# A change to a kernel

A Trainium2 kernel in raw Bass. Each change is traced through the code before it is run; then its result is given, and at the end why.

## The inputs

From the reference program:

~~~python
kernel_name = 'mk_dlrm_tower_d1_rec_r8_1f33e9'
~~~

The reference program's inputs, by name, type and shape:

~~~text
dense_ctx: float32 [512, 16]
ids: int32 [512, 32]
tbl_0: float32 [1250, 16]
tbl_1: float32 [1250, 16]
tbl_2: float32 [1250, 16]
tbl_3: float32 [125000, 16]
tbl_4: float32 [1000, 16]
tbl_5: float32 [125000, 16]
tbl_6: float32 [1000, 16]
tbl_7: float32 [1000, 16]
tbl_8: float32 [1250, 16]
tbl_9: float32 [1000, 16]
tbl_10: float32 [1000, 16]
tbl_11: float32 [125000, 16]
tbl_12: float32 [12500, 16]
tbl_13: float32 [125000, 16]
tbl_14: float32 [1000, 16]
tbl_15: float32 [1000, 16]
tbl_16: float32 [12500, 16]
tbl_17: float32 [1250, 16]
tbl_18: float32 [1250, 16]
tbl_19: float32 [1250, 16]
tbl_20: float32 [1000, 16]
tbl_21: float32 [12500, 16]
tbl_22: float32 [12500, 16]
tbl_23: float32 [1250, 16]
tbl_24: float32 [125000, 16]
tbl_25: float32 [12500, 16]
tbl_26: float32 [125000, 16]
tbl_27: float32 [1250, 16]
tbl_28: float32 [1250, 16]
tbl_29: float32 [12500, 16]
tbl_30: float32 [1250, 16]
tbl_31: float32 [1250, 16]
W_top1: float32 [208, 512]
b_top1: float32 [512]
W_top2: float32 [512, 256]
b_top2: float32 [256]
W_top3: float32 [256, 1]
L0_rec_W0: float32 [32, 32, 64]
L0_rec_W1: float32 [32, 64, 64]
L0_rec_W2: float32 [32, 64, 64]
~~~

## The kernel

This version passes the check below. Parts that the changes do not touch are left out, as marked.

~~~python
from contextlib import ExitStack
import concourse.bass as bass
from concourse import mybir
F32 = mybir.dt.float32
I32 = mybir.dt.int32
ALU = mybir.AluOpType
ACT = mybir.ActivationFunctionType
AX_X = mybir.AxisListType.X
P = 128
BATCH, FIELDS, DIM, HID = 512, 32, 16, 64
CHUNK = 32
N = CHUNK * DIM
PAIR = 2 * N
PAIRS = BATCH // (2 * CHUNK)
STREAMS = 2
MREP = 4
HROWS = P // MREP
TILES = FIELDS // MREP
HHALF = HID // HROWS
L0TILES = FIELDS // 2 // MREP
QUART = 4
GATHERS = 2 * CHUNK // QUART
F_TOP1, F_TOP2 = 512, 256
BLOCKS = [(0, 0, N, 0, GATHERS // 2), (0, N, N, GATHERS // 2, GATHERS // 2)]
BLOCKS += [(pair, 0, PAIR, 0, GATHERS) for pair in range(1, PAIRS)]
LAST = len(BLOCKS) - 1
def stream(b):
    return BLOCKS[b][0] % STREAMS
def turn(b):
    return sum(1 for a in range(b) if stream(a) == stream(b))
BEGUN = [(0, 0), (1, 0), (0, 1), (1, 1), (2, 0), (0, 2), (1, 2), (2, 1),
         (0, 3), (2, 2), (0, 4), (1, 3), (1, 4), (2, 3),
         (0, 5), (2, 4), (0, 6), (1, 5), (1, 6), (2, 5),
         (0, 7), (2, 6), (0, 8), (1, 7), (1, 8), (2, 7), (2, 8)]
INSIDE = {(0, 1): 4, (0, 2): 2}
SPREAD = [(1, 0), (1, 1), (2, 0), (1, 2), (2, 1), (2, 2)]
POOL_TILES = {(1, 0): 0, (1, 1): 2, (2, 0): 1, (2, 1): 3, (1, 2): 3, (2, 2): 3, (1, 3): 3, (1, 4): 3,
              (2, 3): 3, (2, 4): 3, (1, 5): 3, (1, 6): 4, (2, 5): 4, (2, 6): 5, (1, 7): 4, (1, 8): 5,
              (2, 7): 5, (2, 8): 3}
FIRST_GATHERS = 2 * GATHERS
GATHERS_IN = {(1, 1): (8, 2), (2, 0): (5,), (1, 2): (8, 0, 4), (2, 1): (2, 2, 1), (0, 3): (2,),
# ... lines 42 to 44 left out
SPLIT = {8: (3, 3, 2), 7: (3, 2, 2), 6: (3, 3), 5: (3, 2), 4: (2, 2), 3: (3,), 2: (2,)}
SPLIT_LAST = (2, 2, 1)
VTILES = 9
PRING = 4
FRING = 3
RRING = 3
GRING = 4
IN_FLIGHT = 3
FIELDS_ORDER = [0, 1, 6, 2, 3, 7, 4, 5]
def vector_units(step):
    layer, b = step
    if layer == 0:
        if b < 2:
            return [(0, 0, 1), (0, 1, 1), (0, 2, 2), (0, L0TILES, 1)]
        return [(0, 0, L0TILES)]
    units = [(0, t, 2) for t in range(0, TILES, 2)] if step in ((1, 0), (1, 1)) else [(0, 0, 3), (0, 3, 3), (0, 6, 2)]
    t = 0
    for nt in SPLIT[TILES - POOL_TILES[step]] if step != BEGUN[-1] else SPLIT_LAST:
        units.append((1, t, nt))
        t += nt
    assert t == TILES - POOL_TILES[step]
    return units
def pool_units(step):
    layer, b = step
    if layer == 0:
        return [(0, L0TILES)] if b > 1 else []
    return [(1, t) for t in range(TILES - POOL_TILES[step], TILES)]
def tensor_units(step):
    v, p = len(vector_units(step)), len(pool_units(step))
    if step[0] == 0:
        return [("v", u) for u in range(v)] + [("p", u) for u in range(p)]
    order, done, tiles = [], 0, 0
    for u in range(v):
        order.append(("v", u))
        tiles += vector_units(step)[u][2]
        while done < p and tiles >= 3 + 2.5 * done and u < v - 1:
            order.append(("p", done))
            done += 1
        if u == v - 2:
            order += [("p", m) for m in range(done, p)]
    return order
def vector_program():
    program = []
    for step in BEGUN:
        mine = [(step, u) for u in range(len(vector_units(step)))]
        if step in INSIDE:
            at = next(i for i, (outer, u) in enumerate(program)
                      if outer == BEGUN[BEGUN.index(step) - 1] and u == INSIDE[step])
            program[at:at] = mine
        else:
            program += mine
    return program
def tensor_program():
    program = []
    for step in BEGUN:
        mine = [(step, who, u) for who, u in tensor_units(step)]
        if step in INSIDE:
            at = program.index((BEGUN[BEGUN.index(step) - 1], "v", INSIDE[step]))
            program[at:at] = mine
        else:
            program += mine
    for step in SPREAD:
        for g in range(HHALF):
            made = VECTOR[spread_after(step, g) - 1]
            at = program.index((made[0], "v", made[1])) + 1
            while program[at][1] == "spread":
                at += 1
            program.insert(at, (step, "spread", g))
    return program
VECTOR = vector_program()
def vectors_to(step):
    return max(i for i, (of, _) in enumerate(VECTOR) if of == step) + 1
def source(step):
    return step[0] - 1, step[1]
FACTORS = list(dict.fromkeys((step, vector_units(step)[u][0]) for step, u in VECTOR))
FACTOR_USED = [max(i for i, (step, u) in enumerate(VECTOR) if (step, vector_units(step)[u][0]) == entry) + 1
               for entry in FACTORS]
def factor_free(entry):
    e = FACTORS.index(entry)
    return FACTOR_USED[e - FRING] if e >= FRING else 0
def spread_after(step, g):
    return max(factor_free((step, g)), min(vectors_to(source(step)) + 1, VECTOR.index((step, 0))))
TENSOR = tensor_program()
ORDER = sorted(BEGUN, key=lambda step: max(i for i, (of, who, u) in enumerate(TENSOR) if of == step))
POOLS = [(step, u) for step in BEGUN for u in range(len(pool_units(step)))]
POOLS_USED = [(step, u) for step, who, u in TENSOR if who == "p"]
assert VECTOR == [(step, u) for step, who, u in TENSOR if who == "v"]
assert sorted(POOLS) == sorted(POOLS_USED)
def pools_to(step):
    return max([i + 1 for i, (of, _) in enumerate(POOLS) if of == step], default=0)
def pools_used_to(step):
    return max([i + 1 for i, (of, _) in enumerate(POOLS_USED) if of == step], default=0)
SPREADS = [(step, g) for step, who, g in TENSOR if who == "spread"]
COPIED = [step for step in BEGUN if step in SPREAD and pool_units(step)]
def places():
    at, out = 0, []
    for step, u in VECTOR:
        nt = vector_units(step)[u][2]
        if at + nt > VTILES:
            at = 0
        over = [j for j, (first, tiles, _) in enumerate(out) if first < at + nt and at < first + tiles]
        out.append((at, nt, over[-1] + 1 if over else 0))
        at += nt
    return out
PLACES = places()
PLANE = [entry for entry in POOLS if entry[0][0]]
PRODUCT_USED = [POOLS_USED.index(entry) + 1 for entry in PLANE]
COLUMNS = [0]
for _step, _u in VECTOR:
    COLUMNS.append(COLUMNS[-1] + vector_units(_step)[_u][2] * BLOCKS[_step[1]][2])
def sum_places():
    places, due = {}, list(ORDER)
    for i in range(len(VECTOR)):
        while due and vectors_to(due[0]) <= i + 1 and COLUMNS[i + 1] - COLUMNS[vectors_to(due[0])] >= 6 * PAIR:
            places.setdefault(i, []).append(due.pop(0))
    return places, due
SUMS_AFTER, SUMS_LAST = sum_places()
RELU_LAG, SPREAD_LAG, RELAY_LAG, OWN_LEAD = PAIR, PAIR, 9 * PAIR, 2 * PAIR
def scalar_program():
    due = []
    for step in BEGUN:
        due.append((COLUMNS[vectors_to(step)] + RELU_LAG, "relu", step, 0))
        for g in range(HHALF if step[0] else 1):
            free = COLUMNS[factor_free((step, g))]
            if step in SPREAD:
                if step in COPIED and g == 1:
                    due.append((COLUMNS[spread_after(step, g)] + SPREAD_LAG, "copy", step, g))
            elif step[0]:
# ... lines 173 to 177 left out
SCALAR = scalar_program()
PUT = [(step, g) for what, step, g in SCALAR if what == "put"]
assert [step for what, step, g in SCALAR if what == "relu"] == ORDER
assert [step for what, step, g in SCALAR if what == "copy"] == COPIED
def cin_dlrm(nc, table, ids, first_row, unit, w0a, w0b, w0c, w1, w2, wt1, bt1, wt2, bt2, wt3, dense, out):
    with ExitStack() as ctx:
        def sb(name, shape, dt=F32):
            return ctx.enter_context(nc.sbuf_tensor(name, shape, dt))
        def ps(name, shape):
            return ctx.enter_context(nc.psum_tensor(name, shape, F32))
        def sem(name):
            return ctx.enter_context(nc.semaphore(name))
        fields_dram = [nc.dram_tensor(f"fields{b}", (2 * FIELDS, block[2]), F32).ap()
# ... lines 191 to 193 left out
        index = sb("index", [P, PAIRS * GATHERS], I32)
        gathered = sb("gathered", [P, GRING, GATHERS, DIM])
        own = [sb(f"own{s}", [P, PAIR]) for s in range(STREAMS)]
        rotated = [sb(f"rotated{s}", [P, L0TILES, PAIR]) for s in range(STREAMS)]
        opposite = [sb(f"opposite{s}", [P, 2, PAIR // QUART]) for s in range(STREAMS)]
        fields = [sb(f"fields_sb{s}", [P, TILES, PAIR]) for s in range(STREAMS)]
        hidden = [sb(f"hidden{s}", [P, HHALF, PAIR]) for s in range(STREAMS)]
        relu_out = [sb(f"relu_out{n}", [P, N]) for n in range(RRING)]
        vz = sb("vz", [P, VTILES, PAIR])
        pz = sb("pz", [P, PRING, PAIR])
        oz = sb("oz", [P, PAIR // QUART])
        unit_sb = sb("unit_sb", [P, P])
        w0a_sb = sb("w0a_sb", [P, L0TILES * HID])
        w0b_sb = sb("w0b_sb", [P, L0TILES * HID])
        w0c_sb = sb("w0c_sb", [P, MREP, HID])
        w_sb = [sb("w0_sb", [P, L0TILES, HID]),
                sb("w1_sb", [P, HHALF * TILES, HID]), sb("w2_sb", [P, HHALF * TILES, HID])]
        feats = [sb(f"feats{layer}", [P, PAIRS, CHUNK]) for layer in range(3)]
# ... lines 212 to 226 left out
        rows_in = [sem(f"rows_in{b}") for b in range(len(BLOCKS))]
        scratch_in = [[sem(f"scratch_in{s}_{c}") for c in range(2)] for s in range(STREAMS)]
        own_in = [sem(f"own_in{s}") for s in range(STREAMS)]
        rotated_in = [[sem(f"rotated_in{s}_{t}") for t in range(L0TILES)] for s in range(STREAMS)]
        opposite_in = [sem(f"opposite_in{s}") for s in range(STREAMS)]
        fields_in = [[sem(f"fields_in{s}_{t}") for t in range(TILES)] for s in range(STREAMS)]
        w0_in, w0_ready, w1_in, w2_in = sem("w0_in"), sem("w0_ready"), sem("w1_in"), sem("w2_in")
        unit_in = sem("unit_in")
        top_in, stack01_in, stack2_in = sem("top_in"), sem("stack01_in"), sem("stack2_in")
        factor_put, factor_spread, hidden_copied = sem("factor_put"), sem("factor_spread"), sem("hidden_copied")
        vz_ready, vz_used = sem("vz_ready"), sem("vz_used")
        pz_ready, pz_used = sem("pz_ready"), sem("pz_used")
# ... lines 239 to 243 left out
        def factor_of(step, g):
            half = BLOCKS[step[1]][2] // 2
            return factor[FACTORS.index((step, g)) % FRING][:, :, 0:half]
        def acc_of(step, ab):
            return acc[ab * HID:(ab + 1) * HID, ORDER.index(step) % 2, 0:BLOCKS[step[1]][2] // 2]
        def relu_of(step):
            return relu_out[ORDER.index(step) % RRING][:, 0:BLOCKS[step[1]][2] // 2]
        def hidden_of(step, g):
            _, col, cols, _, _ = BLOCKS[step[1]]
            return hidden[stream(step[1])][:, g, col:col + cols]
        def landed(b):
            return 16 * (turn(b) + 1)
        def relay_count(step):
            return 32 * sum(1 for of in BEGUN[:BEGUN.index(step) + 1] if of not in SPREAD and of[0]
                            and stream(of[1]) == stream(step[1]))
        def top1_bank(m):
            return factor[m // 2][:, m % 2, :]
        def top2_bank(m):
            return factor[2][:, m, :]
        block = ctx.enter_context(nc.Block())
        @block.sync
        def _(sp):
            sp.dma_start(ids_sb[:, :], ids).then_inc(ids_in, 16)
            sp.dma_start(first_sb[:, :], first_row).then_inc(ids_in, 16)
            sp.dma_start(w0a_sb[:, :], w0a).then_inc(w0_in, 16)
            sp.dma_start(w0b_sb[:, :], w0b).then_inc(w0_in, 16)
            sp.dma_start(w0c_sb[:, :, :], w0c).then_inc(w0_in, 16)
            sp.dma_start(unit_sb[:, :], unit).then_inc(unit_in, 16)
            sp.dma_start(w_sb[1][:, :, :], w1).then_inc(w1_in, 16)
            sp.dma_start(w_sb[2][:, :, :], w2).then_inc(w2_in, 16)
            sp.dma_start(wt3_sb[:, :], wt3).then_inc(top_in, 16)
            sp.dma_start(bt1_sb[:, :], bt1).then_inc(top_in, 16)
            sp.dma_start(bt2_sb[:, :], bt2).then_inc(top_in, 16)
            def scratch(b):
                pair, _, _, first, rows = BLOCKS[b]
                sp.wait_ge(rows_in[b], 16 * rows)
                for c in range(2):
                    copy = fields_dram[b][c * FIELDS:(c + 1) * FIELDS, :]
                    sp.dma_start(copy.rearrange("m (q x) -> (m q) x", q=QUART),
                                 gathered[:, pair % GRING, first:first + rows, :].rearrange("p b d -> p (b d)")) \
                      .then_inc(scratch_in[stream(b)][c], 16)
            def layer0_operands(b):
                _, col, cols, _, _ = BLOCKS[b]
                span, s = fields_dram[b], stream(b)
                sp.wait_ge(scratch_in[s][0], landed(b))
                if b > 2:
                    before = (0, max(a for a in range(b) if stream(a) == s))
                    sp.wait_ge(vz_ready, vectors_to(before))
                    sp.wait_ge(factor_put, PUT.index((before, 0)) + 1)
                    sp.wait_ge(pz_ready, pools_to(before))
                sp.dma_start(own[s][:, col:col + cols],
                             span[0:FIELDS, None, :].broadcast_to([FIELDS, MREP, cols])).then_inc(own_in[s], 16)
                sp.wait_ge(scratch_in[s][1], landed(b))
                quarter = cols // QUART
                both = bass.AP(span.tensor, span.offset, [[quarter, P], [FIELDS // 2 * cols, 2], [1, quarter]])
                sp.dma_start(opposite[s][:, :, col // QUART:col // QUART + quarter], both) \
                  .then_inc(opposite_in[s], 16)
                sent = [own_in[s], opposite_in[s]]
                for t in range(L0TILES):
                    turned = bass.AP(span.tensor, span.offset + MREP * t * cols,
                                     [[cols, FIELDS], [cols, MREP], [1, cols]])
                    if len(sent) >= IN_FLIGHT:
                        sp.wait_ge(sent[-IN_FLIGHT], landed(b))
                    sp.dma_start(rotated[s][:, t, col:col + cols], turned).then_inc(rotated_in[s][t], 16)
                    sent.append(rotated_in[s][t])
            def field_tiles(b, first=0, end=TILES):
                _, col, cols, _, _ = BLOCKS[b]
                span, s = fields_dram[b], stream(b)
                if b > 2 and first == 0:
                    before = (2, max(a for a in range(b) if stream(a) == s))
                    sp.wait_ge(vz_ready, vectors_to(before))
                    sp.wait_ge(pz_ready, pools_to(before))
                for k in range(first, end):
                    t = FIELDS_ORDER[k]
                    each = bass.AP(span.tensor, span.offset + MREP * t * cols,
                                   [[0, HROWS], [cols, MREP], [1, cols]])
                    if k >= IN_FLIGHT:
                        sp.wait_ge(fields_in[s][FIELDS_ORDER[k - IN_FLIGHT]], landed(b))
                    sp.dma_start(fields[s][:, t, col:col + cols], each).then_inc(fields_in[s][t], 16)
            for b in range(2):
                scratch(b)
                layer0_operands(b)
                field_tiles(b)
            scratch(2)
            layer0_operands(2)
# ... lines 329 to 354 left out
        def _(pool):
            def gather(i):
                pair, j = divmod(i, GATHERS)
                b = next(b for b, (of, _, _, first, rows) in enumerate(BLOCKS)
                         if of == pair and first <= j < first + rows)
                if j == 0 and pair >= GRING:
                    before = max(a for a in range(len(BLOCKS)) if BLOCKS[a][0] == pair - GRING)
                    for c in range(2):
                        pool.wait_ge(scratch_in[stream(before)][c], landed(before))
                nc.gpsimd.indirect_dma_start(
                    gathered[:, pair % GRING, j, :], None, table,
                    bass.IndirectOffsetOnAxis(ap=index[:, i:i + 1], axis=0)).then_inc(rows_in[b], 16)
            def opposite_product(step):
                _, col, cols, _, _ = BLOCKS[step[1]]
                s, quarter = stream(step[1]), cols // QUART
                at = slice(col // QUART, col // QUART + quarter)
                pool.wait_ge(opposite_in[s], landed(step[1]))
                if step[1] > 2:
                    pool.wait_ge(pz_used, pools_used_to((0, step[1] - 1)))
                nc.gpsimd.tensor_tensor(oz[:, 0:quarter], opposite[s][:, 0, at], opposite[s][:, 1, at],
                                        ALU.mult).then_inc(pz_ready, 1)
            def product(step, u):
                _, col, cols, _, _ = BLOCKS[step[1]]
                s = stream(step[1])
                g, t = pool_units(step)[u]
                if step[0] == 1:
                    pool.wait_ge(fields_in[s][t], landed(step[1]))
                if u == 0 and step in SPREAD:
                    pool.wait_ge(hidden_copied, COPIED.index(step) + 1)
                elif u == 0:
                    pool.wait_ge(relayed[s][g], relay_count(step))
                at = PLANE.index((step, u))
                if at >= PRING:
                    pool.wait_ge(pz_used, PRODUCT_USED[at - PRING])
                nc.gpsimd.tensor_tensor(pz[:, at % PRING, 0:cols], fields[s][:, t, col:col + cols],
                                        hidden_of(step, g), ALU.mult).then_inc(pz_ready, 1)
            pool.wait_ge(ids_in, 32)
            nc.gpsimd.tensor_tensor(index[:, :], ids_sb[:, :], first_sb[:, :].broadcast_to([P, PAIRS * GATHERS]),
                                    ALU.add).then_inc(index_ready, 1)
            pool.wait_ge(index_ready, 1)
            for i in range(FIRST_GATHERS):
                gather(i)
            sent = FIRST_GATHERS
            for step, u in POOLS:
                if step in GATHERS_IN:
                    for i in range(sent, sent + GATHERS_IN[step][u]):
                        gather(i)
                    sent += GATHERS_IN[step][u]
                if step[0] == 0:
                    opposite_product(step)
                else:
                    product(step, u)
            assert sent == PAIRS * GATHERS, sent
        @block.vector
        def _(dve):
            dve.wait_ge(w0_in, 48)
            nc.vector.tensor_tensor(w_sb[0][:, :, :].rearrange("p t k -> p (t k)"), w0a_sb[:, :], w0b_sb[:, :],
                                    ALU.add).then_inc(w0_ready, 1)
            def product(i):
                step, u = VECTOR[i]
                layer, b = step
                _, col, cols, _, _ = BLOCKS[b]
                s = stream(b)
                g, t, nt = vector_units(step)[u]
                at, _, free = PLACES[i]
                if free:
                    dve.wait_ge(vz_used, free)
                if layer == 0 and t == L0TILES:
                    quarter = cols // QUART
                    part = slice(col // QUART, col // QUART + quarter)
                    dve.wait_ge(opposite_in[s], landed(b))
                    nc.vector.tensor_tensor(vz[:, at, 0:quarter], opposite[s][:, 0, part], opposite[s][:, 1, part],
                                            ALU.mult).then_inc(vz_ready, 1)
                    return
                if step in SPREAD:
                    dve.wait_ge(factor_spread, SPREADS.index((step, g)) + 1)
                    if g == 1 and step in COPIED:
                        dve.wait_ge(hidden_copied, COPIED.index(step) + 1)
                else:
                    dve.wait_ge(factor_put, PUT.index((step, g)) + 1)
                for tile in range(t, t + nt):
                    if layer == 0:
                        dve.wait_ge(rotated_in[s][tile], landed(b))
                    elif layer == 1 and g == 0:
                        dve.wait_ge(fields_in[s][tile], landed(b))
                src = fields[s] if layer else rotated[s]
                half = cols // 2
                nc.vector.tensor_tensor(vz[:, at:at + nt, 0:cols].rearrange("p t (a n) -> p t a n", n=half),
                                        src[:, t:t + nt, col:col + cols].rearrange("p t (a n) -> p t a n", n=half),
                                        factor_of(step, g)[:, None, :, :].broadcast_to([P, nt, 2, half]),
                                        ALU.mult).then_inc(vz_ready, 1)
            def dim_sums(step):
                layer, b = step
                pair, col, cols, _, _ = BLOCKS[b]
                first, count = col // DIM // 2, cols // DIM // 2
                dve.wait_ge(relu_done, ORDER.index(step) + 1)
                nc.vector.tensor_reduce(feats[layer][:, pair, first:first + count],
                                        relu_of(step).rearrange("p (b d) -> p b d", d=DIM),
                                        op=ALU.add, axis=AX_X).then_inc(sums_done, 1)
            for i in range(len(VECTOR)):
                product(i)
                for done in SUMS_AFTER.get(i, []):
                    dim_sums(done)
            for done in SUMS_LAST:
                dim_sums(done)
        @block.scalar
        def _(act):
            def put_factor(step, g):
                _, col, cols, _, _ = BLOCKS[step[1]]
                s = stream(step[1])
                if factor_free((step, g)):
                    act.wait_ge(vz_ready, factor_free((step, g)))
                if step[0] == 0:
                    act.wait_ge(own_in[s], landed(step[1]))
                    src = own[s][:, col:col + cols]
                else:
                    act.wait_ge(relayed[s][g], relay_count(step))
                    src = hidden_of(step, g)
                nc.scalar.activation(factor_of(step, g), src.rearrange("p (a n) -> p a n", a=2),
                                     ACT.Copy).then_inc(factor_put, 1)
            def copy_hidden(step, g):
                act.wait_ge(factor_spread, SPREADS.index((step, g)) + 1)
                before = source(step)
                if pool_units(before):
                    act.wait_ge(pz_ready, pools_to(before))
                nc.scalar.activation(hidden_of(step, g).rearrange("p (a n) -> p a n", a=2), factor_of(step, g),
                                     ACT.Copy).then_inc(hidden_copied, 1)
            def relu(step):
                n = ORDER.index(step)
# ... lines 484 to 496 left out
            def relay(step):
                _, col, cols, _, _ = BLOCKS[step[1]]
                s = stream(step[1])
                act.wait_ge(relu_done, ORDER.index(step) + 1)
                for g in range(HHALF):
                    for ab in range(2):
                        row, at = ab * HID + g * HROWS, col + ab * cols // 2
                        act.dma_start(hidden[s][:, g, at:at + cols // 2],
                                      relu_of(step)[row:row + HROWS, None, :]
                                      .broadcast_to([HROWS, MREP, cols // 2])).then_inc(relayed[s][g], 16)
            for what, step, g in SCALAR:
                if what == "put":
                    put_factor(step, g)
                elif what == "copy":
                    copy_hidden(step, g)
                else:
                    relu(step)
                    if step[0] < 2 and (step[0] + 1, step[1]) not in SPREAD:
                        relay(step)
            act.wait_ge(top_in, 112)
            for m in range(F_TOP1 // P):
                act.wait_ge(top1_ps, m + 1)
                nc.scalar.activation(top1[:, m, :], top1_bank(m),
                                     ACT.Relu, bias=bt1_sb[:, m:m + 1]).then_inc(top1_done, 1)
# ... lines 521 to 533 left out
        def _(pe):
            def spread(step, g):
                before, half = source(step), BLOCKS[step[1]][2] // 2
                pe.wait_ge(relu_done, ORDER.index(before) + 1)
                if factor_free((step, g)):
                    pe.wait_ge(vz_ready, factor_free((step, g)))
                for ab in range(2):
                    row = ab * HID + g * HROWS
                    last = nc.tensor.matmul(factor_of(step, g)[:, ab, :], unit_sb[row:row + HROWS, :],
                                            relu_of(before)[row:row + HROWS, :], start=True, stop=True)
                last.then_inc(factor_spread, 1)
            def contract(step, who, u, start, stop):
                layer, b = step
                cols = BLOCKS[b][2]
                half, quarter = cols // 2, cols // QUART
                if start and ORDER.index(step) >= 2:
                    pe.wait_ge(relu_done, ORDER.index(step) - 1)
                if who == "v":
                    g, t, nt = vector_units(step)[u]
                    i = VECTOR.index((step, u))
                    pe.wait_ge(vz_ready, i + 1)
                    at = PLACES[i][0]
                    pieces = [(g * TILES + t + j, vz[:, at + j, 0:cols]) for j in range(nt)]
                    quarters = vz[:, at, 0:quarter]
                else:
                    g, t = pool_units(step)[u]
                    pe.wait_ge(pz_ready, POOLS.index((step, u)) + 1)
                    pieces = [(g * TILES + t, pz[:, PLANE.index((step, u)) % PRING, 0:cols])] if layer else []
                    quarters = oz[:, 0:quarter]
                if layer == 0 and t == L0TILES:
                    pieces = []
                    for q in (0, 2, 1, 3):
                        part = slice(q % 2 * quarter, (q % 2 + 1) * quarter)
                        last = nc.tensor.matmul(acc_of(step, q // 2)[:, part], w0c_sb[:, q, :], quarters,
                                                start=False, stop=q % 2 == 1)
                for j, (kt, z) in enumerate(pieces):
                    for ab in range(2):
                        last = nc.tensor.matmul(acc_of(step, ab), w_sb[layer][:, kt, :],
                                                z[:, ab * half:(ab + 1) * half],
                                                start=start and j == 0, stop=stop and j == len(pieces) - 1)
                last.then_inc(vz_used if who == "v" else pz_used, 1)
            pe.wait_ge(w0_ready, 1)
            pe.wait_ge(w1_in, 16)
            pe.wait_ge(w2_in, 16)
            pe.wait_ge(unit_in, 16)
            for at, (step, who, u) in enumerate(TENSOR):
                if who == "spread":
                    spread(step, u)
                else:
                    mine = [k for k, item in enumerate(TENSOR) if item[0] == step and item[1] != "spread"]
                    contract(step, who, u, at == mine[0], at == mine[-1])
            pe.wait_ge(top_in, 112)
            pe.wait_ge(stack01_in, 64)
            pe.wait_ge(vz_ready, len(VECTOR))
            for m in range(F_TOP1 // P):
                nc.tensor.matmul(top1_bank(m), wt1_sb[:, m * P:(m + 1) * P], stack01, start=True, stop=False)
# ... lines 590 to 605 left out
def kernel(**inputs):
# ... lines 607 to 610 left out
    first = np.cumsum([0] + [t.shape[0] for t in tables[:-1]])
    table = np.concatenate([np.asarray(t) for t in tables], axis=0)
    ids = np.array(inputs["ids"]).reshape(PAIRS, QUART, GATHERS, FIELDS)
    ids[0] = ids[0].reshape(2, 2, 2, GATHERS // 2, FIELDS).transpose(0, 2, 1, 3, 4).reshape(ids[0].shape)
    ids = np.ascontiguousarray(ids.transpose(3, 1, 0, 2).reshape(P, PAIRS * GATHERS))
    first_row = np.ascontiguousarray(np.repeat(first.astype(np.int32), QUART)[:, None])
    w0 = np.asarray(inputs["L0_rec_W0"])
    w0a = np.zeros((FIELDS, MREP, L0TILES, HID), w0.dtype)
    w0b = np.zeros((FIELDS, MREP, L0TILES, HID), w0.dtype)
    h = np.arange(FIELDS)
    for r in range(FIELDS // 2):
        w0a[:, r % MREP, r // MREP] = w0[h, (h + r) % FIELDS]
        if r:
            w0b[:, r % MREP, r // MREP] = w0[(h + r) % FIELDS, h]
    w0c = np.zeros((FIELDS, MREP, MREP, HID), w0.dtype)
    for i in range(MREP):
        w0c[:, i, i] = w0[h, (h + FIELDS // 2) % FIELDS]
    unit = np.zeros((HHALF * 2, HROWS, HROWS, MREP), np.float32)
    unit[:, np.arange(HROWS), np.arange(HROWS)] = 1
    def upper(w):
        w = np.asarray(w).reshape(TILES, MREP, HHALF, HROWS, HID).transpose(3, 1, 2, 0, 4)
        return np.ascontiguousarray(w.reshape(P, HHALF * TILES, HID))
    def columns(v, tiles):
        return np.ascontiguousarray(np.asarray(v).reshape(tiles, P).T)
    dense = np.asarray(inputs["dense_ctx"]).reshape(PAIRS, 2, CHUNK, DIM).transpose(3, 1, 0, 2)
    arrays = {
        "table": table, "ids": ids, "first_row": first_row, "unit": unit.reshape(P, P),
        "w0a": w0a.reshape(P, -1), "w0b": w0b.reshape(P, -1),
        "w0c": w0c.reshape(P, MREP, HID),
        "w1": upper(inputs["L0_rec_W1"]), "w2": upper(inputs["L0_rec_W2"]),
        "wt1": np.asarray(inputs["W_top1"]), "bt1": columns(inputs["b_top1"], F_TOP1 // P),
        "wt2": np.asarray(inputs["W_top2"]), "bt2": columns(inputs["b_top2"], F_TOP2 // P),
# ... lines 643 to 647 left out
    args = [nc.dram_tensor(k, v.shape, mybir.dt.from_np(v.dtype), kind="ExternalInput").ap()
            for k, v in arrays.items()]
    out = nc.dram_tensor("out_y", (BATCH, 1), F32, kind="ExternalOutput").ap()
# ... lines 651 to 654 left out
~~~

## The check

Each version is built for the chip and then run in the instruction-level simulator with its race detector on. The run must end, and the outputs must be finite and agree with the reference within bounds. A version can fail by a data race, a semaphore race, a deadlock, NaN or inf, wrong values, a read of memory that it has not written, or a refusal by the build. The simulator fills memory that was never written with NaN and refuses most reads of bytes that still belong to an earlier tile. The race detector takes semaphore waits and drains, with what follows from them, as order. Queue order serves between TensorE's matmuls and transposes, except in the row-tile case below; on another engine it does not order a compute instruction's write after an earlier compute instruction's read, whatever the distance. It also counts as data races, when nothing orders them, two engines on one PSUM bank and 32-partition quadrant, reads included; two matmuls from different row tiles of one tiling mode into one bank and quadrant; and two Pool instructions in which different Q7 cores both read or both write the same 16 partitions, the cores being counted from each operand's start partition. A wait on an engine's compute instruction covers its earlier compute instructions. Most reads of SBUF or PSUM bytes last written under another tensor's name are refused, padding included.

## Change 1, to the kernel above

~~~diff
--- before.py
+++ after.py
@@ -33,6 +33,7 @@
          (0, 5), (2, 4), (0, 6), (1, 5), (1, 6), (2, 5),
          (0, 7), (2, 6), (0, 8), (1, 7), (1, 8), (2, 7), (2, 8)]
 INSIDE = {(0, 1): 4, (0, 2): 2}
+DIRECT = (0, 1)
 SPREAD = [(1, 0), (1, 1), (2, 0), (1, 2), (2, 1), (2, 2)]
 POOL_TILES = {(1, 0): 0, (1, 1): 2, (2, 0): 1, (2, 1): 3, (1, 2): 3, (2, 2): 3, (1, 3): 3, (1, 4): 3,
               (2, 3): 3, (2, 4): 3, (1, 5): 3, (1, 6): 4, (2, 5): 4, (2, 6): 5, (1, 7): 4, (1, 8): 5,
@@ -54,8 +55,8 @@
 def vector_units(step):
     layer, b = step
     if layer == 0:
-        if b < 2:
-            return [(0, 0, 1), (0, 1, 1), (0, 2, 2), (0, L0TILES, 1)]
+        if b in DIRECT:
+            return [(0, t, 1) for t in range(L0TILES + 1)]
         return [(0, 0, L0TILES)]
     units = [(0, t, 2) for t in range(0, TILES, 2)] if step in ((1, 0), (1, 1)) else [(0, 0, 3), (0, 3, 3), (0, 6, 2)]
     t = 0
@@ -67,7 +68,7 @@
 def pool_units(step):
     layer, b = step
     if layer == 0:
-        return [(0, L0TILES)] if b > 1 else []
+        return [(0, L0TILES)] if b not in DIRECT else []
     return [(1, t) for t in range(TILES - POOL_TILES[step], TILES)]
 def tensor_units(step):
     v, p = len(vector_units(step)), len(pool_units(step))
@@ -103,10 +104,11 @@
             program[at:at] = mine
         else:
             program += mine
-    for step in SPREAD:
-        for g in range(HHALF):
-            made = VECTOR[spread_after(step, g) - 1]
-            at = program.index((made[0], "v", made[1])) + 1
+    for step, g in FACTORS:
+        if step in SPREAD or spread_from_gathered(step):
+            after = spread_after(step, g)
+            made = VECTOR[after - 1]
+            at = program.index((made[0], "v", made[1])) + 1 if after else 0
             while program[at][1] == "spread":
                 at += 1
             program.insert(at, (step, "spread", g))
@@ -116,13 +118,29 @@
     return max(i for i, (of, _) in enumerate(VECTOR) if of == step) + 1
 def source(step):
     return step[0] - 1, step[1]
-FACTORS = list(dict.fromkeys((step, vector_units(step)[u][0]) for step, u in VECTOR))
-FACTOR_USED = [max(i for i, (step, u) in enumerate(VECTOR) if (step, vector_units(step)[u][0]) == entry) + 1
+def spread_from_gathered(step):
+    return step[0] == 0 and step[1] in DIRECT
+OWN = L0TILES + 1
+def factor_entry(step, u):
+    g, t, _ = vector_units(step)[u]
+    return step, t if spread_from_gathered(step) else g
+def factor_entries():
+    entries = []
+    for step, u in VECTOR:
+        if u == 0 and spread_from_gathered(step):
+            entries.append((step, OWN))
+        entries.append(factor_entry(step, u))
+    return list(dict.fromkeys(entries))
+FACTORS = factor_entries()
+FACTOR_USED = [max(i for i, (step, u) in enumerate(VECTOR)
+                   if factor_entry(step, u) == entry or entry == (step, OWN) and u == 0) + 1
                for entry in FACTORS]
 def factor_free(entry):
     e = FACTORS.index(entry)
     return FACTOR_USED[e - FRING] if e >= FRING else 0
 def spread_after(step, g):
+    if spread_from_gathered(step):
+        return max(factor_free((step, g)), max(0, VECTOR.index((step, 0)) - 2))
     return max(factor_free((step, g)), min(vectors_to(source(step)) + 1, VECTOR.index((step, 0))))
 TENSOR = tensor_program()
 ORDER = sorted(BEGUN, key=lambda step: max(i for i, (of, who, u) in enumerate(TENSOR) if of == step))
@@ -135,6 +153,7 @@
 def pools_used_to(step):
     return max([i + 1 for i, (of, _) in enumerate(POOLS_USED) if of == step], default=0)
 SPREADS = [(step, g) for step, who, g in TENSOR if who == "spread"]
+SPREAD_WAVES = [(step, g) for step, g in SPREADS if spread_from_gathered(step) and g != L0TILES]
 COPIED = [step for step in BEGUN if step in SPREAD and pool_units(step)]
 def places():
     at, out = 0, []
@@ -166,7 +185,9 @@
         due.append((COLUMNS[vectors_to(step)] + RELU_LAG, "relu", step, 0))
         for g in range(HHALF if step[0] else 1):
             free = COLUMNS[factor_free((step, g))]
-            if step in SPREAD:
+            if spread_from_gathered(step):
+                due.append((COLUMNS[spread_after(step, OWN)], "own", step, 0))
+            elif step in SPREAD:
                 if step in COPIED and g == 1:
                     due.append((COLUMNS[spread_after(step, g)] + SPREAD_LAG, "copy", step, g))
             elif step[0]:
@@ -179,7 +200,7 @@
 PUT = [(step, g) for what, step, g in SCALAR if what == "put"]
 assert [step for what, step, g in SCALAR if what == "relu"] == ORDER
 assert [step for what, step, g in SCALAR if what == "copy"] == COPIED
-def cin_dlrm(nc, table, ids, first_row, unit, w0a, w0b, w0c, w1, w2, wt1, bt1, wt2, bt2, wt3, dense, out):
+def cin_dlrm(nc, table, ids, first_row, unit, turned, across, w0a, w0b, w0c, w1, w2, wt1, bt1, wt2, bt2, wt3, dense, out):
     with ExitStack() as ctx:
         def sb(name, shape, dt=F32):
             return ctx.enter_context(nc.sbuf_tensor(name, shape, dt))
@@ -195,7 +216,7 @@
         gathered = sb("gathered", [P, GRING, GATHERS, DIM])
         own = [sb(f"own{s}", [P, PAIR]) for s in range(STREAMS)]
         rotated = [sb(f"rotated{s}", [P, L0TILES, PAIR]) for s in range(STREAMS)]
-        opposite = [sb(f"opposite{s}", [P, 2, PAIR // QUART]) for s in range(STREAMS)]
+        opposite = [sb(f"opposite{s}", [P, PAIR // QUART]) for s in range(STREAMS)]
         fields = [sb(f"fields_sb{s}", [P, TILES, PAIR]) for s in range(STREAMS)]
         hidden = [sb(f"hidden{s}", [P, HHALF, PAIR]) for s in range(STREAMS)]
         relu_out = [sb(f"relu_out{n}", [P, N]) for n in range(RRING)]
@@ -203,9 +224,11 @@
         pz = sb("pz", [P, PRING, PAIR])
         oz = sb("oz", [P, PAIR // QUART])
         unit_sb = sb("unit_sb", [P, P])
+        turned_sb = sb("turned_sb", [P, L0TILES, P])
+        across_sb = sb("across_sb", [P, P])
         w0a_sb = sb("w0a_sb", [P, L0TILES * HID])
         w0b_sb = sb("w0b_sb", [P, L0TILES * HID])
-        w0c_sb = sb("w0c_sb", [P, MREP, HID])
+        w0c_sb = sb("w0c_sb", [P, QUART, HID])
         w_sb = [sb("w0_sb", [P, L0TILES, HID]),
                 sb("w1_sb", [P, HHALF * TILES, HID]), sb("w2_sb", [P, HHALF * TILES, HID])]
         feats = [sb(f"feats{layer}", [P, PAIRS, CHUNK]) for layer in range(3)]
@@ -232,6 +255,7 @@
         fields_in = [[sem(f"fields_in{s}_{t}") for t in range(TILES)] for s in range(STREAMS)]
         w0_in, w0_ready, w1_in, w2_in = sem("w0_in"), sem("w0_ready"), sem("w1_in"), sem("w2_in")
         unit_in = sem("unit_in")
+        wave_done, own_copied = sem("wave_done"), sem("own_copied")
         top_in, stack01_in, stack2_in = sem("top_in"), sem("stack01_in"), sem("stack2_in")
         factor_put, factor_spread, hidden_copied = sem("factor_put"), sem("factor_spread"), sem("hidden_copied")
         vz_ready, vz_used = sem("vz_ready"), sem("vz_used")
@@ -251,6 +275,11 @@
         def hidden_of(step, g):
             _, col, cols, _, _ = BLOCKS[step[1]]
             return hidden[stream(step[1])][:, g, col:col + cols]
+        def quarter_rows(b):
+            pair, _, _, first, rows = BLOCKS[b]
+            return gathered[:, pair % GRING, first:first + rows, :].rearrange("p b d -> p (b d)")
+        def operands_in(b):
+            return 16 * sum(1 for a in range(b + 1) if a not in DIRECT and stream(a) == stream(b))
         def landed(b):
             return 16 * (turn(b) + 1)
         def relay_count(step):
@@ -265,10 +294,12 @@
         def _(sp):
             sp.dma_start(ids_sb[:, :], ids).then_inc(ids_in, 16)
             sp.dma_start(first_sb[:, :], first_row).then_inc(ids_in, 16)
+            sp.dma_start(unit_sb[:, :], unit).then_inc(unit_in, 16)
+            sp.dma_start(turned_sb[:, :, :], turned).then_inc(unit_in, 16)
+            sp.dma_start(across_sb[:, :], across).then_inc(unit_in, 16)
             sp.dma_start(w0a_sb[:, :], w0a).then_inc(w0_in, 16)
             sp.dma_start(w0b_sb[:, :], w0b).then_inc(w0_in, 16)
             sp.dma_start(w0c_sb[:, :, :], w0c).then_inc(w0_in, 16)
-            sp.dma_start(unit_sb[:, :], unit).then_inc(unit_in, 16)
             sp.dma_start(w_sb[1][:, :, :], w1).then_inc(w1_in, 16)
             sp.dma_start(w_sb[2][:, :, :], w2).then_inc(w2_in, 16)
             sp.dma_start(wt3_sb[:, :], wt3).then_inc(top_in, 16)
@@ -279,8 +310,8 @@
                 sp.wait_ge(rows_in[b], 16 * rows)
                 for c in range(2):
                     copy = fields_dram[b][c * FIELDS:(c + 1) * FIELDS, :]
-                    sp.dma_start(copy.rearrange("m (q x) -> (m q) x", q=QUART),
-                                 gathered[:, pair % GRING, first:first + rows, :].rearrange("p b d -> p (b d)")) \
+                    sp.dma_start(copy.rearrange("m (q x) -> q m x", q=QUART),
+                                 quarter_rows(b)) \
                       .then_inc(scratch_in[stream(b)][c], 16)
             def layer0_operands(b):
                 _, col, cols, _, _ = BLOCKS[b]
@@ -289,21 +320,22 @@
                 if b > 2:
                     before = (0, max(a for a in range(b) if stream(a) == s))
                     sp.wait_ge(vz_ready, vectors_to(before))
-                    sp.wait_ge(factor_put, PUT.index((before, 0)) + 1)
-                    sp.wait_ge(pz_ready, pools_to(before))
+                    if before[1] not in DIRECT:
+                        sp.wait_ge(factor_put, PUT.index((before, 0)) + 1)
+                        sp.wait_ge(pz_ready, pools_to(before))
                 sp.dma_start(own[s][:, col:col + cols],
                              span[0:FIELDS, None, :].broadcast_to([FIELDS, MREP, cols])).then_inc(own_in[s], 16)
                 sp.wait_ge(scratch_in[s][1], landed(b))
                 quarter = cols // QUART
-                both = bass.AP(span.tensor, span.offset, [[quarter, P], [FIELDS // 2 * cols, 2], [1, quarter]])
-                sp.dma_start(opposite[s][:, :, col // QUART:col // QUART + quarter], both) \
-                  .then_inc(opposite_in[s], 16)
+                far = bass.AP(span.tensor, span.offset + FIELDS // 2 * cols,
+                              [[quarter, QUART], [cols, FIELDS], [1, quarter]])
+                sp.dma_start(opposite[s][:, :], far).then_inc(opposite_in[s], 16)
                 sent = [own_in[s], opposite_in[s]]
                 for t in range(L0TILES):
                     turned = bass.AP(span.tensor, span.offset + MREP * t * cols,
                                      [[cols, FIELDS], [cols, MREP], [1, cols]])
                     if len(sent) >= IN_FLIGHT:
-                        sp.wait_ge(sent[-IN_FLIGHT], landed(b))
+                        sp.wait_ge(sent[-IN_FLIGHT], operands_in(b))
                     sp.dma_start(rotated[s][:, t, col:col + cols], turned).then_inc(rotated_in[s][t], 16)
                     sent.append(rotated_in[s][t])
             def field_tiles(b, first=0, end=TILES):
@@ -320,9 +352,8 @@
                     if k >= IN_FLIGHT:
                         sp.wait_ge(fields_in[s][FIELDS_ORDER[k - IN_FLIGHT]], landed(b))
                     sp.dma_start(fields[s][:, t, col:col + cols], each).then_inc(fields_in[s][t], 16)
-            for b in range(2):
+            for b in DIRECT:
                 scratch(b)
-                layer0_operands(b)
                 field_tiles(b)
             scratch(2)
             layer0_operands(2)
@@ -361,17 +392,20 @@
                     before = max(a for a in range(len(BLOCKS)) if BLOCKS[a][0] == pair - GRING)
                     for c in range(2):
                         pool.wait_ge(scratch_in[stream(before)][c], landed(before))
+                    if before in DIRECT:
+                        pool.wait_ge(vz_ready, vectors_to((0, before)))
+                    else:
+                        pool.wait_ge(pz_ready, pools_to((0, before)))
                 nc.gpsimd.indirect_dma_start(
                     gathered[:, pair % GRING, j, :], None, table,
                     bass.IndirectOffsetOnAxis(ap=index[:, i:i + 1], axis=0)).then_inc(rows_in[b], 16)
             def opposite_product(step):
                 _, col, cols, _, _ = BLOCKS[step[1]]
                 s, quarter = stream(step[1]), cols // QUART
-                at = slice(col // QUART, col // QUART + quarter)
-                pool.wait_ge(opposite_in[s], landed(step[1]))
+                pool.wait_ge(opposite_in[s], operands_in(step[1]))
                 if step[1] > 2:
                     pool.wait_ge(pz_used, pools_used_to((0, step[1] - 1)))
-                nc.gpsimd.tensor_tensor(oz[:, 0:quarter], opposite[s][:, 0, at], opposite[s][:, 1, at],
+                nc.gpsimd.tensor_tensor(oz[:, 0:quarter], quarter_rows(step[1]), opposite[s][:, :],
                                         ALU.mult).then_inc(pz_ready, 1)
             def product(step, u):
                 _, col, cols, _, _ = BLOCKS[step[1]]
@@ -419,12 +453,8 @@
                 at, _, free = PLACES[i]
                 if free:
                     dve.wait_ge(vz_used, free)
-                if layer == 0 and t == L0TILES:
-                    quarter = cols // QUART
-                    part = slice(col // QUART, col // QUART + quarter)
-                    dve.wait_ge(opposite_in[s], landed(b))
-                    nc.vector.tensor_tensor(vz[:, at, 0:quarter], opposite[s][:, 0, part], opposite[s][:, 1, part],
-                                            ALU.mult).then_inc(vz_ready, 1)
+                if spread_from_gathered(step):
+                    direct_product(step, t, at)
                     return
                 if step in SPREAD:
                     dve.wait_ge(factor_spread, SPREADS.index((step, g)) + 1)
@@ -434,7 +464,7 @@
                     dve.wait_ge(factor_put, PUT.index((step, g)) + 1)
                 for tile in range(t, t + nt):
                     if layer == 0:
-                        dve.wait_ge(rotated_in[s][tile], landed(b))
+                        dve.wait_ge(rotated_in[s][tile], operands_in(b))
                     elif layer == 1 and g == 0:
                         dve.wait_ge(fields_in[s][tile], landed(b))
                 src = fields[s] if layer else rotated[s]
@@ -443,6 +473,18 @@
                                         src[:, t:t + nt, col:col + cols].rearrange("p t (a n) -> p t a n", n=half),
                                         factor_of(step, g)[:, None, :, :].broadcast_to([P, nt, 2, half]),
                                         ALU.mult).then_inc(vz_ready, 1)
+            def direct_product(step, t, at):
+                _, col, cols, _, _ = BLOCKS[step[1]]
+                half, quarter = cols // 2, cols // QUART
+                dve.wait_ge(factor_spread, SPREADS.index((step, t)) + 1)
+                if t == L0TILES:
+                    nc.vector.tensor_tensor(vz[:, at, 0:quarter], quarter_rows(step[1]),
+                                            factor_of(step, t)[:, 0, 0:quarter], ALU.mult).then_inc(vz_ready, 1)
+                    return
+                dve.wait_ge(own_copied, DIRECT.index(step[1]) + 1)
+                nc.vector.tensor_tensor(vz[:, at, 0:cols].rearrange("p (a n) -> p a n", n=half),
+                                        own[stream(step[1])][:, col:col + cols].rearrange("p (a n) -> p a n", n=half),
+                                        factor_of(step, t), ALU.mult).then_inc(vz_ready, 1)
             def dim_sums(step):
                 layer, b = step
                 pair, col, cols, _, _ = BLOCKS[b]
@@ -465,13 +507,18 @@
                 if factor_free((step, g)):
                     act.wait_ge(vz_ready, factor_free((step, g)))
                 if step[0] == 0:
-                    act.wait_ge(own_in[s], landed(step[1]))
+                    act.wait_ge(own_in[s], operands_in(step[1]))
                     src = own[s][:, col:col + cols]
                 else:
                     act.wait_ge(relayed[s][g], relay_count(step))
                     src = hidden_of(step, g)
                 nc.scalar.activation(factor_of(step, g), src.rearrange("p (a n) -> p a n", a=2),
                                      ACT.Copy).then_inc(factor_put, 1)
+            def copy_own(step):
+                _, col, cols, _, _ = BLOCKS[step[1]]
+                act.wait_ge(factor_spread, SPREADS.index((step, OWN)) + 1)
+                nc.scalar.activation(own[stream(step[1])][:, col:col + cols].rearrange("p (a n) -> p a n", a=2),
+                                     factor_of(step, OWN), ACT.Copy).then_inc(own_copied, 1)
             def copy_hidden(step, g):
                 act.wait_ge(factor_spread, SPREADS.index((step, g)) + 1)
                 before = source(step)
@@ -507,6 +554,8 @@
             for what, step, g in SCALAR:
                 if what == "put":
                     put_factor(step, g)
+                elif what == "own":
+                    copy_own(step)
                 elif what == "copy":
                     copy_hidden(step, g)
                 else:
@@ -542,6 +591,26 @@
                     last = nc.tensor.matmul(factor_of(step, g)[:, ab, :], unit_sb[row:row + HROWS, :],
                                             relu_of(before)[row:row + HROWS, :], start=True, stop=True)
                 last.then_inc(factor_spread, 1)
+            def spread_gathered(step, g):
+                b = step[1]
+                rows, quarter = quarter_rows(b), BLOCKS[b][2] // QUART
+                if factor_free((step, g)):
+                    pe.wait_ge(vz_ready, factor_free((step, g)))
+                if g == L0TILES:
+                    nc.tensor.matmul(factor_of(step, g)[:, 0, 0:quarter], across_sb[:, :], rows,
+                                     start=True, stop=True).then_inc(factor_spread, 1)
+                    return
+                pe.wait_ge(rows_in[b], 16 * BLOCKS[b][4])
+                for wave in range(2):
+                    if wave:
+                        pe.wait_ge(wave_done, SPREAD_WAVES.index((step, g)) + 1)
+                    for ab in range(2):
+                        q = 2 * ab + wave
+                        row = slice(q * FIELDS, (q + 1) * FIELDS)
+                        by = unit_sb[row, :] if g == OWN else turned_sb[row, g, :]
+                        last = nc.tensor.matmul(factor_of(step, g)[:, ab, wave * quarter:(wave + 1) * quarter],
+                                                by, rows[row, :], start=True, stop=True)
+                    last.then_inc(factor_spread if wave else wave_done, 1)
             def contract(step, who, u, start, stop):
                 layer, b = step
                 cols = BLOCKS[b][2]
@@ -572,12 +641,14 @@
                                                 z[:, ab * half:(ab + 1) * half],
                                                 start=start and j == 0, stop=stop and j == len(pieces) - 1)
                 last.then_inc(vz_used if who == "v" else pz_used, 1)
+            pe.wait_ge(unit_in, 48)
             pe.wait_ge(w0_ready, 1)
             pe.wait_ge(w1_in, 16)
             pe.wait_ge(w2_in, 16)
-            pe.wait_ge(unit_in, 16)
             for at, (step, who, u) in enumerate(TENSOR):
-                if who == "spread":
+                if who == "spread" and spread_from_gathered(step):
+                    spread_gathered(step, u)
+                elif who == "spread":
                     spread(step, u)
                 else:
                     mine = [k for k, item in enumerate(TENSOR) if item[0] == step and item[1] != "spread"]
@@ -612,8 +683,8 @@
     table = np.concatenate([np.asarray(t) for t in tables], axis=0)
     ids = np.array(inputs["ids"]).reshape(PAIRS, QUART, GATHERS, FIELDS)
     ids[0] = ids[0].reshape(2, 2, 2, GATHERS // 2, FIELDS).transpose(0, 2, 1, 3, 4).reshape(ids[0].shape)
-    ids = np.ascontiguousarray(ids.transpose(3, 1, 0, 2).reshape(P, PAIRS * GATHERS))
-    first_row = np.ascontiguousarray(np.repeat(first.astype(np.int32), QUART)[:, None])
+    ids = np.ascontiguousarray(ids.transpose(1, 3, 0, 2).reshape(P, PAIRS * GATHERS))
+    first_row = np.ascontiguousarray(np.tile(first.astype(np.int32), QUART)[:, None])
     w0 = np.asarray(inputs["L0_rec_W0"])
     w0a = np.zeros((FIELDS, MREP, L0TILES, HID), w0.dtype)
     w0b = np.zeros((FIELDS, MREP, L0TILES, HID), w0.dtype)
@@ -622,11 +693,17 @@
         w0a[:, r % MREP, r // MREP] = w0[h, (h + r) % FIELDS]
         if r:
             w0b[:, r % MREP, r // MREP] = w0[(h + r) % FIELDS, h]
-    w0c = np.zeros((FIELDS, MREP, MREP, HID), w0.dtype)
-    for i in range(MREP):
-        w0c[:, i, i] = w0[h, (h + FIELDS // 2) % FIELDS]
+    w0c = np.zeros((QUART, FIELDS, QUART, HID), w0.dtype)
+    for i in range(QUART):
+        w0c[i, :, i] = w0[h, (h + FIELDS // 2) % FIELDS]
     unit = np.zeros((HHALF * 2, HROWS, HROWS, MREP), np.float32)
     unit[:, np.arange(HROWS), np.arange(HROWS)] = 1
+    turned = np.zeros((QUART, FIELDS, L0TILES, FIELDS, MREP), np.float32)
+    across = np.zeros((QUART, FIELDS, QUART, FIELDS), np.float32)
+    for r in range(FIELDS // 2):
+        turned[:, (h + r) % FIELDS, r // MREP, h, r % MREP] = 1
+    for i in range(QUART):
+        across[i, (h + FIELDS // 2) % FIELDS, i, h] = 1
     def upper(w):
         w = np.asarray(w).reshape(TILES, MREP, HHALF, HROWS, HID).transpose(3, 1, 2, 0, 4)
         return np.ascontiguousarray(w.reshape(P, HHALF * TILES, HID))
@@ -635,8 +712,9 @@
     dense = np.asarray(inputs["dense_ctx"]).reshape(PAIRS, 2, CHUNK, DIM).transpose(3, 1, 0, 2)
     arrays = {
         "table": table, "ids": ids, "first_row": first_row, "unit": unit.reshape(P, P),
+        "turned": turned.reshape(P, L0TILES, P), "across": across.reshape(P, P),
         "w0a": w0a.reshape(P, -1), "w0b": w0b.reshape(P, -1),
-        "w0c": w0c.reshape(P, MREP, HID),
+        "w0c": w0c.reshape(P, QUART, HID),
         "w1": upper(inputs["L0_rec_W1"]), "w2": upper(inputs["L0_rec_W2"]),
         "wt1": np.asarray(inputs["W_top1"]), "bt1": columns(inputs["b_top1"], F_TOP1 // P),
         "wt2": np.asarray(inputs["W_top2"]), "bt2": columns(inputs["b_top2"], F_TOP2 // P),
~~~

### Trace

1. The diff in order.
- `DIRECT = (0, 1)`; `vector_units`, `pool_units`: layer 0 of blocks 0 and 1 becomes five one-tile vector units.
- `tensor_program`, `factor_entries`, `FACTOR_USED`, `factor_free`, `spread_after`: new ring entries over the 3 PSUM `factor` slots, with `OWN` = 5. `SPREAD_WAVES`; SCALAR item `"own"`.
- `opposite` shrinks to [128, 256]; `turned_sb`, `across_sb`, `wave_done`, `own_copied` are added; `w0c_sb` is reordered.
- `quarter_rows`, `operands_in`; setup loads reordered, `unit_in` reaches 48.
- `scratch` writes DRAM in (q, m) order; `layer0_operands` loads only the far fields, and its counts use `operands_in`.
- The SP loop over blocks 0 and 1 loses `layer0_operands(b)`.
- Gathers gain waits on `vz_ready` or `pz_ready`; `opposite_product` reads `gathered`.
- Added: `direct_product`, `copy_own`, `spread_gathered`. Host side: partition order (q, field), `turned`, `across`, `w0c`.

2. Ring arithmetic. VECTOR indices: (0,0) 0-4, (1,0) units 0-3 at 5-8, (0,1) at 9-13, (1,0) units 4-6 at 14-16. FACTORS: (0,0) OWN,0..4 are e0-e5, (1,0)g0 is e6, (0,1) OWN,0..4 are e7-e12, (1,0)g1 is e13. FACTOR_USED starts 1,1,2,3,4,5,9,10,10,11,12. Tile 2 of (0,0) reuses the OWN slot after `vz_ready` 1. Is ACT's read of that slot covered? Product 0 waits `own_copied` before it raises `vz_ready`, so it is. Tile 3 waits 1, tile 4 waits 2; (0,1) tile 1 waits 9, the end of e6. Each spread sits in TENSOR before the contraction that needs its product.

3. Could ACT order deadlock? `own` of (0,0) is due at column 0. `relu` of (0,0) is due at 2560+1024 = 3584; `own` of (0,1) at COLUMNS[7] = 4608. The PE needs that relu for (1,0)g0 before it reaches the (0,1) OWN spread, and 3584 comes first. Part of `scalar_program` is left out; the due values agree with an ordered list.

4. Row tiles in PSUM. Wave 0 uses q = 0 into `[:, 0]` and q = 2 into `[:, 1]`; `top1_bank` uses 512-column halves, so these are two banks. Wave 1 puts q = 1 and q = 3 into the same banks, from other row tiles. `pe.wait_ge(wave_done, ...)` separates them; the increment is on the last matmul of wave 0, and the Trainium skill's TensorE page states that matmuls complete in program order. `start=True` in wave 1 clears bits and not data, by the PSUM page, and nothing accumulates there.

5. Values. `turned` sends field h+r to output partition 4h + r%4 for tile r//4, which is what the `rotated` pattern gives. `unit` gives field h on 4h+i. `across` sends (i, h+16) to (i, h), and `w0c[i, :, i]` fits (q, field). For block 0, 8 rows × 16 = 128 = quarter; for a full block 256. `np.tile(first, 4)` matches the ids transpose. These agree.

6. `gathered` reuse. Gather 64 (pair 4) has `before` = 1: it waits `scratch_in` 32 on both copies and `vz_ready` 14, which covers PE and DVE reads. Pair 5 waits for Pool's (0,2) product, issued earlier. The sum 32+10+5+12+5 = 64 shows gather 64 falls in step (0,3), after (0,2). `opposite_product` reads rows that SP waited for through `rows_in` before it issued the scratch copy. Closed.

7. Reused operands. Block 3 overwrites `own[0]` after `vz_ready` 14, which follows both ACT copies. `operands_in(2)` = 16 and `operands_in(3)` = 16 are right, since blocks 0 and 1 no longer raise those semaphores. PUT no longer holds (0,0) or (0,1), and the new `if before[1] not in DIRECT` avoids looking them up.

8. The removed call in the SP loop. Which waits went with it? `layer0_operands(b)` held `sp.wait_ge(scratch_in[s][0], landed(b))` and `sp.wait_ge(scratch_in[s][1], landed(b))`. The loop is now `scratch(b)` then `field_tiles(b)`. For b = 0, `scratch` waits `rows_in[0]` ≥ 16·8 = 128 and issues two DMAs into `fields_dram[0]` rows 0-31 and 32-63, each raising `scratch_in[0][c]` by 16 on completion. It does not wait for either.

9. Does `field_tiles` wait? Its `if b > 2 and first == 0` branch is skipped for b = 0. At k = 0, t = 0, the source is `span.offset + 0` with `[[0, 32], [512, 4], [1, 512]]`: DRAM rows 0-3 of `fields_dram[0]`, written by the c = 0 copy still in flight. `k >= IN_FLIGHT` is false at k = 0, 1, 2, so tiles 0, 1, 6 (rows 0-3, 4-7, 24-27) go out with no wait. From k = 3 the waits are on `fields_in`, the completions of other readers, and come only after those three loads have gone out. For b = 1 the same occurs with `fields_dram[1]`.

10. Does the shared SP queue order the pair? The Trainium skill's DMA page says no: a DMA that reads what an earlier one writes must have its issuer wait on the first's completion semaphore. Could another engine's wait close it? The only printed `scratch_in` waits elsewhere are for gathers of pair 4 on, on Pool, far later and not upstream of these SP DMAs. The left-out SP lines come after the loop and `layer0_operands(2)`, so they cannot precede the issue. For b = 2, `layer0_operands(2)` still carries the waits; only the direct blocks are exposed.

11. Weighing. The read of `fields_dram[0]` against the scratch write has no ordering edge on any schedule, and is met at the first field tile, before layer 1. If timing let the read run early it could also fetch unwritten DRAM, yet the missing edge itself is the reportable fault. The PSUM waves, ring and host layouts close. The forecast is a DRAM data race between the `scratch` copy and the `field_tiles` load.

Verdict before the run: it fails with a data race (chance of passing: 4 in 100).

### Result

The version failed with a data race.

~~~text
RaceCondition: Single-core race (core 0)
READ(fields0) without proper synchronization with prior op WRITE(fields0) that updates scratch_in0_0 to 16, but this READ only waited on scratch_in0_0 >= 0. Both are SDMA packets (numbered per (queue, engine) ring, over the whole run, in the order their producers registered them): prior is packets on HWDGE queue of SP (qSPDynamicHW) engines 0,1,2,3 (#13 on engine 0); current is packets on HWDGE queue of SP (qSPDynamicHW) engines 0,1,2,3,4,5,6,7,8,9,10,11,12,13,14,15 (#15 on engine 0): the two DMAs spray these bytes over their engines differently (or the simulator does not know which engine mov [cut]
Prior Instruction I-66 :  SP DMACopy wait:S[rows_in0]>=128 out=[dt.float32@fields0_set:[[128, 4], [512, 32], [1, 128]]] in=[dt.float32@gathered_set:[[1024, 128], [1, 1], [1, 128]]] queue=qSPDynamicHW mode=Copy oob_is_err=True cce_op=AluOpType.bypass single_packet=False ant_dge_precooked=False  update:S[scratch_in0_0]+=16
Current Instruction I-68 :  SP DMACopy out=[dt.float32@fields_sb0_set:[[8192, 128], [1, 1], [1, 512]]] in=[dt.float32@fields0_set:[[0, 32], [512, 4], [1, 512]]] queue=qSPDynamicHW mode=Copy oob_is_err=True cce_op=AluOpType.bypass single_packet=False ant_dge_precooked=False  update:S[fields_in0_0]+=16
~~~

## Trying a fix

Steps 8 to 10 found it: I-66 is block 0's `scratch` write, I-68 its first `field_tiles` read, which waited only for `scratch_in0_0 >= 0`. Block 1 repeats it. Both waits return: `scratch_in[0][1]` also keeps block 3's increment behind the 32 that gather 64 counts.

~~~diff
--- before.py
+++ after.py
@@ -355,4 +355,6 @@
             for b in DIRECT:
                 scratch(b)
+                for c in range(2):
+                    sp.wait_ge(scratch_in[stream(b)][c], landed(b))
                 field_tiles(b)
             scratch(2)
~~~

SP now waits for 16 and then 32 on both semaphores of stream 0, so every field tile follows its copy, and block 3's increments follow the counted ones. The copies need only gathers already issued by Pool, so no deadlock comes from these waits. No memory is added. The remaining risk is a second fault in the new PSUM waves, ring reuse or ACT order that the first race hid; the trace closes most of these. Chance of passing: 81 in 100.

The patched version passed the check.

The run confirms that the waits end the reported race and that no second fault shows in the simulator; the patched version was not run on a chip. The patch cures the fault and keeps the change. No run left out the c = 1 wait alone, so its stated need for gather 64's count rests on reading the code, part of the SP program being left out. That wait gives up the overlap of the first field loads with the c = 1 copy, whose rows they do not read.

## Why change 1 failed

The deciding rule is that of the Trainium skill's DMA page: a DMA that reads what an earlier DMA wrote needs its issuer to wait on the first one's completion semaphore. Before the change, the wait on `scratch_in[s][0]` inside the dropped `layer0_operands(b)` gave `field_tiles` that order, since the field tiles read only DRAM rows 0-31, which the c = 0 copy writes. A chip would be harmed as well: the load can fetch stale DRAM bytes.

The trace in hindsight. The forecast before the run was right. Steps 8 to 10 decided it: the waits that left with the removed call, the unguarded first field load, and no order from the shared SP queue. One line of step 1 is too broad: `layer0_operands` still loads `own` and `rotated`, and its `opposite` load is what is cut down to the far fields. Step 6 called the reuse of `gathered` closed too early: with the dropped waits gone, no printed wait on `scratch_in[0]` puts block 3's increments after the 32 that gather 64 counts. Step 3 rested partly on left-out lines of `scalar_program`, and step 4 inferred the bank layout from `top1_bank`, the `factor` declaration being left out. The pass of the patched version settles for the simulator that ring, waves, gathers and layouts hold.

To carry over. When a change removes a call, list the semaphore waits inside it and find each later instruction, and each count that another engine waits for, that relied on them; a shared queue does not make a DMA's read follow an earlier DMA's write.
